# A change to a kernel

A Trainium2 kernel in raw Bass. Each change is traced through the code before it is run; then its result is given, and at the end why.

## The inputs

From the reference program:

~~~python
kernel_name = 'mk_xattn_ffn_d2_seqx_r4_5bd88a'
~~~

The reference program's inputs, by name, type and shape:

~~~text
x: float32 [4, 1024, 256]
ctx_768: float32 [4, 64, 192]
L0_xattn_w_q: float32 [256, 1024]
L0_xattn_w_kv: float32 [192, 2048]
L0_xattn_w_out: float32 [1024, 256]
L0_xattn_b_out: float32 [256]
L0_ffn_w_gate: float32 [768, 256]
L0_ffn_w_up: float32 [768, 256]
L0_ffn_w_down: float32 [256, 768]
L1_xattn_Wq: float32 [256, 1024]
L1_xattn_Wk: float32 [192, 1024]
L1_xattn_Wv: float32 [192, 1024]
L1_xattn_Wo: float32 [1024, 256]
L1_xattn_bo: float32 [256]
L1_xattn_q_down: float32 [256, 32]
L1_xattn_q_up: float32 [32, 1024]
L1_xattn_q_alpha: float32 [1]
L1_xattn_k_down: float32 [192, 32]
L1_xattn_k_up: float32 [32, 1024]
L1_xattn_k_alpha: float32 [1]
L1_xattn_v_down: float32 [192, 32]
L1_xattn_v_up: float32 [32, 1024]
L1_xattn_v_alpha: float32 [1]
L1_xattn_o_down: float32 [1024, 32]
L1_xattn_o_up: float32 [32, 256]
L1_xattn_o_alpha: float32 [1]
L1_xattn_Wk_ipa: float32 [192, 1024]
L1_xattn_Wv_ipa: float32 [192, 1024]
L1_ffn_Wr: float32 [256, 8]
L1_ffn_br: float32 [8]
L1_ffn_W1: float32 [8, 256, 1024]
L1_ffn_b1: float32 [8, 1024]
L1_ffn_W2: float32 [8, 1024, 256]
L1_ffn_b2: float32 [8, 256]
~~~

## The kernel

This version passes the check below. Parts that the changes do not touch are left out, as marked.

~~~python
from contextlib import ExitStack
import concourse.bass as bass
from concourse import mybir
F32 = mybir.dt.float32
I16 = mybir.dt.int16
I32 = mybir.dt.int32
U16 = mybir.dt.uint16
U32 = mybir.dt.uint32
F16 = mybir.dt.float16
ALU = mybir.AluOpType
ACT = mybir.ActivationFunctionType
AX = mybir.AxisListType
RMAX = bass.bass_isa.ReduceOp.max
P = 128
B, S, D = 4, 1024, 256
T = B * S
NT = T // P
DT = D // P
KV, C = 64, 192
C1 = C - P
H, HD = 16, 64
INNER = H * HD
NP = INNER // P
IPA = 4
RANK = 32
FF, QB = 768, 32
FT = FF // P
CH = 512
NC = T // CH
# ... lines 30 to 39 stand in the diff
P_SCALE = 32768.0
MAGIC = 12582912.0
QACT = 32767.0
class Scope:
    taken = []
    def __init__(self, nc, tag):
        self.nc, self.tag, self.ctx = nc, tag, ExitStack()
    def __enter__(self):
        self.ctx.__enter__()
        return self
    def __exit__(self, *a):
        return self.ctx.__exit__(*a)
    def sb(self, name, shape, dt=F32):
        return self.ctx.enter_context(self.nc.sbuf_tensor(f"{self.tag}_{name}", shape, dt))
    def ps(self, name, shape, dt=F32):
        return self.ctx.enter_context(self.nc.psum_tensor(f"{self.tag}_{name}", shape, dt))
    def sem(self, name):
        sem = self.ctx.enter_context(self.nc.semaphore(f"{self.tag}_{name}"))
        self.taken.append(sem)
        return sem
# ... lines 60 to 68 left out
def need(eng, sem, n):
    if not (isinstance(n, int) and n <= 0):
        eng.wait_ge(sem, n)
def in_steps(eng, n, lead, lag, step):
    for k in range(-lead, 4):
        step(k, k % 2)
    with eng.Fori(2, n // 2 - 2, 1) as i:
        for j in range(2):
            step(2 * i + j, j)
    for k in range(n - 4, n + lag):
        step(k, k % 2)
def there(t, n):
    return not isinstance(t, int) or 0 <= t < n
def load(nc, ctx_in, ident, ctxT):
    with Scope(nc, "ld") as s:
        crow = s.sb("crow", [P, 2, C])
        pT = s.ps("pT", [P, 4, P])
        cin = s.sem("cin")
        idz, idr, ctx_t = s.sem("idz"), s.sem("idr"), s.sem("ctx_t")
        block = s.block()
        @block.sync
        def _(sp):
            sp.dma_start(crow[:, :, :], ctx_in.rearrange("(r b) k c -> (b k) r c", r=2)).then_inc(cin, 16)
        @block.gpsimd
        def _(pool):
            nc.gpsimd.memset(ident[:, :], 0.0).then_inc(idz, 1)
            pool.wait_ge(idz, 1)
            nc.gpsimd.affine_select(out=ident[:, :], in_=ident[:, :], compare_op=ALU.not_equal, fill=1.0,
                                    base=0, pattern=[[-1, P]], channel_multiplier=1).then_inc(idr, 1)
        @block.tensor
        def _(pe):
            pe.wait_ge(idr, 1)
            pe.wait_ge(cin, 16)
            for r in range(2):
                nc.tensor.transpose(pT[:, 2 * r, :], crow[:, r, 0:P], ident[:, :])
                last = nc.tensor.transpose(pT[0:C1, 2 * r + 1, :], crow[:, r, P:C], ident[:, :])
            last.then_inc(ctx_t, 1)
        @block.vector
        def _(dve):
            dve.wait_ge(ctx_t, 1)
            for r in range(2):
                nc.vector.tensor_copy(ctxT[:, 0, r * P:(r + 1) * P], pT[:, 2 * r, :])
                nc.vector.tensor_copy(ctxT[0:C1, 1, r * P:(r + 1) * P], pT[0:C1, 2 * r + 1, :])
def prepare_attention(nc, tag, w, ctxT, ident, M, VW, unscale, x=None, x_res=None, stats=None, x_in=()):
    lora = "q_down" in w
    RING = 6
    with Scope(nc, tag) as s:
# ... lines 116 to 120 left out
        if lora:
            wki, wvi = (s.sb(n, [P, 2, INNER]) for n in ("wki", "wvi"))
            down = s.sb("down", [P, 3, 2, RANK])
            odown = s.sb("odown", [P, NP, RANK])
            up = s.sb("up", [RANK, INNER])
# ... lines 126 to 130 left out
        ring = s.ps("ring", [P, RING, CH])
# ... lines 132 to 135 left out
        bound, scale = s.sb("bound", [P, 2]), s.sb("scale", [P, 2])
        block = s.block()
        first, second = [], []
# ... lines 139 to 157 left out
        def _(sp):
            for loads, sem in ((first, early), (second, late)):
                if lora and loads is second:
                    sp.dma_start(up[:, :], w["q_up"]).then_inc(up_in, 16)
                for dst, src in loads:
                    sp.dma_start(dst, src).then_inc(sem, 16)
            for g, sem in enumerate(x_in):
# ... lines 165 to 168 left out
            if lora:
                for n, key in enumerate(("k_up", "v_up")):
                    sp.wait_ge(used, n + 1)
                    sp.dma_start(up[:, :], w[key]).then_inc(up_in, 16)
# ... lines 173 to 179 left out
        def _(pe):
# ... lines 181 to 186 left out
            pe.wait_ge(early, 16 * len(first))
            if lora:
                for i in range(3):
# ... lines 190 to 206 left out
                    pe.sem_inc(used, 1)
# ... lines 208 to 227 left out
            for base, ipa in ((wk, wki if lora else None), (wv, wvi if lora else None)):
                if base is wv:
                    pe.wait_ge(late, 16 * len(second))
                for j in range(NP):
                    b = bank()
                    parts = [(base, 0, KV - IPA), (ipa, KV - IPA, KV)] if lora else [(base, 0, KV)]
# ... lines 234 to 256 left out
        def _(dve):
# ... lines 258 to 262 left out
            dve.wait_ge(early, 16 * len(first))
            if lora:
                nc.vector.tensor_scalar(alpha_r[:, :], alpha[:, :], 1.0 / RANK, None, ALU.mult).then_inc(alpha_s, 1)
                dve.wait_ge(alpha_s, 1)
                for i, wt in enumerate((wq, wk, wv)):
# ... lines 268 to 275 left out
                    for t in range(2):
                        m = rows["qkv"[i]][t]
                        for c in range(2):
                            b = bank()
                            part = wt[0:m, t, c * CH:(c + 1) * CH]
                            nc.vector.scalar_tensor_tensor(out=part, in0=ring[0:m, b, :], scalar=alpha_r[0:m, i:i + 1],
                                                           in1=part, op0=ALU.mult, op1=ALU.add).then_inc(moved, 1)
# ... lines 283 to 285 left out
                for g in range(4):
                    b = bank()
                    part = wo[:, 2 * g:2 * g + 2, :]
                    nc.vector.scalar_tensor_tensor(out=part, in0=ring[:, b, :].rearrange("p (t n) -> p t n", t=2),
                                                   scalar=alpha_r[:, 3:4], in1=part,
                                                   op0=ALU.mult, op1=ALU.add).then_inc(moved, 1)
# ... lines 292 to 314 left out
            def then(ins):
                k[0] += 1
                ins.then_inc(chain, 1)
                dve.wait_ge(chain, k[0])
# ... lines 319 to 327 left out
            dve.sem_inc(sc_r, 1)
            m = 0
            for hi, lo, col in results:
# ... lines 331 to 333 left out
                nc.vector.scalar_tensor_tensor(out=lo, in0=ring[:, b, :].rearrange("p (b n) -> p b n", b=hi.shape[1]),
                                               scalar=scale[:, col:col + 1], in1=hi,
                                               op0=ALU.mult, op1=ALU.subtract).then_inc(moved, 1)
# ... lines 337 to 343 left out
        def _(act):
            act.wait_ge(sc_r, 1)
            for m, (hi, lo, col) in enumerate(results):
                act.wait_ge(made, steps_before + m + 1)
                b = (steps_before + m) % RING
                nc.scalar.activation(hi, ring[:, b, :].rearrange("p (b n) -> p b n", b=hi.shape[1]), ACT.Copy,
                                     scale=scale[:, col:col + 1]).then_inc(hi_r, 1)
def rstd_of(nc, tag, stats, mv, rstd, nmr=None):
    with Scope(nc, tag) as s:
# ... lines 353 to 356 left out
        def _(dve):
# ... lines 358 to 361 left out
            nc.vector.tensor_scalar(ve[:, :], mv[:, :, 1], EPS, None, ALU.add).then_inc(a, 1)
# ... lines 363 to 380 left out
def attention(nc, tag, groups, bias_in, x_res, mv, rstd, nmr, stats, ident, M, VW, unscale, experts_w=None, ssq=None):
# ... lines 382 to 384 left out
    with Scope(nc, tag) as s:
        xn = s.sb("xn", [P, 2, D])
        xnT_hi, xnT_lo = ([s.sb(f"xnT_{n}{j}", [P, DT, P], F16) for j in range(2)] for n in ("hi", "lo"))
# ... lines 388 to 391 left out
        pT_hi, pT_lo = ([s.sb(f"pT_{n}{j}", [P, NP, P], F16) for j in range(2)] for n in ("hi", "lo"))
        bias = s.sb("bias", [P, D])
# ... lines 394 to 396 left out
        ps_y = s.ps("ps_y", [P, CH])
# ... lines 398 to 411 left out
        def _(sp):
            sp.dma_start(bias[:, :], bias_in.unsqueeze(0).to_broadcast([P, D])).then_inc(bias_s, 16)
# ... lines 414 to 428 left out
        def _(pe):
# ... lines 430 to 436 left out
            def scores(t, j):
                pe.wait_ge(xhi_r, t + 1)
                pe.wait_ge(xlo_r, t + 1)
# ... lines 440 to 442 left out
                parts = [(xnT_hi[j], m[0]), (xnT_hi[j], m[1]), (xnT_lo[j], m[0])]
# ... lines 444 to 468 left out
            def step(k, j):
                if there(k + 3, NT):
                    scores(k + 3, (j + 3) % 2)
                if there(k + 4, NT):
                    turn_x(k + 4, j % 2)
                if there(k, NT):
                    turn_probs(k, j)
                if there(k - 1, NT):
                    output(k - 1, (j + 1) % 2)
            in_steps_by(nc.tensor, NT, 4, 1, NS, step)
        @block.scalar
        def _(act):
            def norm(t, j):
                need(act, xT_r, t - 1)
                nc.scalar.activation(xn[:, j, :], tile(x_res, t), ACT.Identity, bias=nmr[:, bass.ds(t, 1)],
                                     scale=rstd[:, bass.ds(t, 1)]).then_inc(xn_r, 1)
            def high_x(t, j):
                act.wait_ge(xT_r, t + 1)
                need(act, sc_r, t - 1)
                nc.scalar.mul(xnT_hi[j][:, :, :], turned(ps_xT), XN_SCALE).then_inc(xhi_r, 1)
# ... lines 489 to 492 left out
            def high_p(t, j):
                need(act, y_r, t - 1)
                for g in range(2):
                    act.wait_ge(pT_r, 2 * t + g + 1)
                    nc.scalar.mul(pT_hi[j][:, 4 * g:4 * g + 4, :], ps_p[:, 4 * g:4 * g + 4, :], P_SCALE).then_inc(phi_r, 1)
            def exps(t, j):
                act.wait_ge(sub_r, t + 1)
                nc.scalar.activation(sc[j][:, :, :], sc[j][:, :, :], ACT.Exp, scale=unscale[:, 0:1]).then_inc(exp_r, 1)
            def squares(t, j):
                act.wait_ge(half_in[j], 16 * (t // 2 + 1))
                act.sem_inc(arrived, 1)
                nc.scalar.activation(half[j][:, :], half[j][:, :], ACT.Square, accum_out=ssq[:, bass.ds(t, 1)]
                                     ).then_inc(ssq_r, 1)
            def step(k, j):
                if there(k + 4, NT):
                    norm(k + 4, j % 2)
                if there(k + 3, NT):
                    take_scores(k + 3, (j + 3) % NS)
                if there(k + 4, NT):
                    high_x(k + 4, j % 2)
                if there(k, NT):
                    high_p(k, j % 2)
                if there(k + 2, NT):
                    exps(k + 2, (j + 2) % NS)
                if experts_w and there(k, NT):
                    squares(k, j % 2)
            in_steps_by(nc.scalar, NT, 4, 0, NS, step)
        @block.vector
        def _(dve):
# ... lines 522 to 526 left out
            def rest_x(t, j):
                dve.wait_ge(xhi_r, t + 1)
                nc.vector.scalar_tensor_tensor(out=xnT_lo[j][:, :, :], in0=turned(ps_xT), scalar=XN_SCALE,
                                               in1=xnT_hi[j][:, :, :], op0=ALU.mult, op1=ALU.subtract).then_inc(xlo_r, 1)
            def rest_p(t, j):
                for g in range(2):
                    dve.wait_ge(phi_r, 2 * t + g + 1)
                    nc.vector.scalar_tensor_tensor(out=pT_lo[j][:, 4 * g:4 * g + 4, :], in0=ps_p[:, 4 * g:4 * g + 4, :],
                                                   scalar=P_SCALE, in1=pT_hi[j][:, 4 * g:4 * g + 4, :],
                                                   op0=ALU.mult, op1=ALU.subtract).then_inc(plo_r, 1)
# ... lines 537 to 544 left out
            def residual(t):
                dve.wait_ge(y_r, t + 1)
                dve.wait_ge(xb_r, t + 1)
                nc.vector.scalar_tensor_tensor(out=tile(x_res, t), in0=ps_y[:, 0:D], scalar=unscale[:, 1:2],
                                               in1=tile(x_res, t), op0=ALU.mult, op1=ALU.add).then_inc(res_r, 1)
# ... lines 550 to 552 left out
            def step(k, j):
                if there(k - 2, NT):
                    residual(k - 2)
                if there(k + 1, NT):
                    sums(k + 1, (j + 1) % NS)
                if there(k - 2, NT):
                    statistics(k - 2)
                if there(k + 1, NT):
                    inverses(k + 1, (j + 1) % NS)
                if there(k + 3, NT):
                    maxima(k + 3, (j + 3) % NS)
                if there(k + 4, NT):
                    rest_x(k + 4, j % 2)
                if there(k, NT):
                    rest_p(k, j % 2)
            in_steps_by(nc.vector, NT, 4, 2, NS, step)
        @block.gpsimd
        def _(pool):
# ... lines 571 to 575 left out
            def subtract(t, j):
# ... lines 577 to 581 left out
            def add_bias(t):
                pool.wait_ge(xn_r, t + 1)
                nc.gpsimd.tensor_tensor(tile(x_res, t), tile(x_res, t), bias[:, :], ALU.add).then_inc(xb_r, 1)
            def step(k, j):
                if there(k + 1, NT):
                    normalise(k + 1, (j + 1) % NS)
                if there(k + 3, NT):
                    subtract(k + 3, (j + 3) % NS)
                if there(k + 4, NT):
                    add_bias(k + 4)
            pool.wait_ge(bias_s, 16)
            in_steps_by(nc.gpsimd, NT, 4, 0, NS, step)
def quantise_weights(nc, w_gate, w_up, w_down, WgT, WuT, WdT, ident):
    NB = FF * D // (P * QB)
    with Scope(nc, "qw") as s:
        w = [s.sb(f"w{i}", [P, NB, QB]) for i in range(3)]
        am, sc, rs = s.sb("am", [P, NB]), s.sb("sc", [P, NB]), s.sb("rs", [P, NB])
        ring = s.ps("ring", [P, 4, CH])
# ... lines 600 to 608 left out
        def _(dve):
            n = [0]
            def then(ins):
                n[0] += 1
                ins.then_inc(c, 1)
                dve.wait_ge(c, n[0])
            for i in range(3):
# ... lines 616 to 623 left out
                nc.vector.tensor_tensor(wi, wi, sc[:, :].unsqueeze(2).to_broadcast(per), ALU.mult).then_inc(ready, 1)
            m = 0
            for i, dst in enumerate((WgT, WuT)):
                for g in range(3):
                    m += 1
                    dve.wait_ge(made, m)
                    nc.vector.tensor_copy(dst[:, :, 2 * g * P:(2 * g + 2) * P],
                                          ring[:, (m - 1) % 4, :].rearrange("p (d n) -> p d n", d=DT)).then_inc(moved, 1)
# ... lines 632 to 653 left out
def quantise_input(nc, x_res, mv, rstd, scale_x, xqT, ident):
    TC = CH // P
    with Scope(nc, "qx") as s:
        xn = [s.sb(f"xn{j}", [P, TC, D]) for j in range(2)]
        am, top, gm, inv = s.sb("am", [P, NC]), s.sb("top", [P, 1]), s.sb("gm", [P, 1]), s.sb("inv", [P, 1])
        ps = [s.ps(f"ps{j}", [P, DT, CH]) for j in range(2)]
        c, xn_r, am_r, top_r, gm_r, t_r, e_r, m_r = (
            s.sem(n) for n in ("c", "xn_r", "am_r", "top_r", "gm_r", "t_r", "e_r", "m_r"))
        block = s.block()
        @block.vector
        def _(dve):
# ... lines 665 to 688 left out
            for n in range(4):
                part = xqT[:, :, n * (T // 4):(n + 1) * (T // 4)]
                nc.vector.tensor_scalar(part, part, inv[:, 0:1], MAGIC, ALU.mult, ALU.add).then_inc(m_r, 1)
# ... lines 692 to 700 left out
        def _(pe):
            def turn(g, j):
# ... lines 703 to 708 left out
                last.then_inc(t_r, 1)
# ... lines 710 to 715 left out
        def _(act):
            with nc.scalar.Fori(0, NC // 2, 1) as i:
                for j in range(2):
                    act.wait_ge(t_r, 2 * i + j + 1)
                    nc.scalar.copy(xqT[:, :, bass.ds((2 * i + j) * CH, CH)], ps[j][:, :, :]).then_inc(e_r, 1)
def gated_mlp(nc, x_res, stats, scale_x, xqT, WgT, WuT, WdT, up_dram, gate):
# ... lines 722 to 724 left out
    with Scope(nc, "gm") as s:
# ... lines 726 to 734 left out
        with Scope(nc, "gu") as z:
# ... lines 736 to 766 left out
            def _(act):
                with nc.scalar.Fori(0, NC, 1) as k:
                    for o in range(FT):
                        act.wait_ge(g_mm, FT * k + o + 1)
                        nc.scalar.activation(gate[:, bass.ds((FT * k + o) * CH, CH)], bank[o][:, :], ACT.Copy,
                                             scale=scale_x[:, 0:1]).then_inc(g_ev, 1)
                def up_half(k, h, first):
# ... lines 774 to 776 left out
                    for i in range(HF):
                        act.wait_ge(u_mm, FT * k + h * HF + i + 1)
                        nc.scalar.activation(stg[h][:, i * CH:(i + 1) * CH], bank[h * HF + i][:, :], ACT.Copy,
                                             scale=scale_x[:, 0:1]).then_inc(u_ev, 1)
                def sigmoid(u, h):
                    act.wait_ge(gq_r, u + 1)
                    nc.scalar.activation(unit(u), gq[h][:, :], ACT.Sigmoid, scale=sc[:, SG:SG + 1]).then_inc(sig_r, 1)
# ... lines 784 to 866 left out
        with Scope(nc, "go") as z:
# ... lines 868 to 882 left out
            def _(act):
                def up_levels(k, h, first):
# ... lines 885 to 888 left out
                    nc.scalar.activation(uf[h], stg[h][:, :], ACT.Copy, scale=sc[:, IU:IU + 1],
                                         bias=MAGIC).then_inc(um_r, 1)
                    act.wait_ge(um_r, u + 1)
                    nc.scalar.activation(uf[h], uf[h], ACT.Copy, bias=-MAGIC).then_inc(uq_r, 1)
# ... lines 893 to 937 left out
        with Scope(nc, "gd") as z:
# ... lines 939 to 948 left out
            def _(act):
                with nc.scalar.Fori(0, NT // 2, 1) as i:
                    for j in range(2):
                        act.wait_ge(ev, 2 * i + j + 1)
                        nc.scalar.copy(tile(x_res, 2 * i + j), new[j]).then_inc(new_c, 1)
            @block.vector
            def _(dve):
                def levels(k, j, first):
                    if not first:
                        dve.wait_ge(mm, TC * (k - 1))
                    nc.vector.tensor_scalar(lv[j], gate[:, bass.ds(k * FT * CH, FT * CH)].rearrange("p (o n) -> p o n", o=FT),
                                            sc[:, IG:IG + 1], MAGIC, ALU.mult, ALU.add).then_inc(o_mg, 1)
                    dve.wait_ge(o_mg, k + 1)
                    nc.vector.tensor_scalar(lv[j], lv[j], MAGIC, None, ALU.subtract).then_inc(o_lv, 1)
                def residual(k, i, first=False):
# ... lines 964 to 967 left out
                    nc.vector.scalar_tensor_tensor(out=new[j], in0=bank[j][:, 0:D], scalar=sc[:, 7:8],
                                                   in1=tile(x_res, t), op0=ALU.mult, op1=ALU.add).then_inc(ev, 1)
# ... lines 970 to 1006 left out
def route(nc, w, b1T, x_res, mv, rstd, ident, w1, w2, ssq, unscale, xs, acc, table):
    TK = 8
# ... lines 1009 to 1011 left out
    with Scope(nc, "rt") as s:
# ... lines 1013 to 1024 left out
        run = s.sb("run", [P, E])
# ... lines 1026 to 1028 left out
        meta = s.sb("meta", [P, TK, 2, 2])
# ... lines 1030 to 1040 left out
        pad = s.sb("pad", [P, ROW])
        ntf, nti, jump = s.sb("ntf", [P, E]), s.sb("nti", [P, E], I32), s.sb("jump", [P, E])
# ... lines 1043 to 1045 left out
        tf = s.sb("tf", [P, 2, NTL])
        cnt = s.sb("cnt", [P, E], I32)
        ps_t = [s.ps(f"ps_t{j}", [P, CH]) for j in range(2)]
        ps_r = [s.ps(f"ps_r{j}", [P, CH]) for j in range(2)]
        ps_c = [s.ps(f"ps_c{j}", [P, CH]) for j in range(2)]
        (r_in, cst, xn_r, t_r, xt_r, sc_mm, sc_r, c, e_r, d_r, b1_t, b1_c, ind_r, rank_mm, cnt_r, padded,
         pay0, pay1, meta_r, acc_in) = (s.sem(n) for n in (
# ... lines 1053 to 1055 left out
        begun, arrived = s.sem("begun"), s.sem("arrived")
# ... lines 1057 to 1061 left out
        def tile(buf, t):
            return buf[:, bass.ds(t, 1), :].rearrange("p a d -> p (a d)")
        def split_half(part, e, m, h):
            return (w1, w2)[m][part][:, bass.ds(e, 1), h * (WN // 2):(h + 1) * (WN // 2)].rearrange("p a n -> p (a n)")
        def walk(eng, tile_step, chunk_step, all_counted=None):
# ... lines 1067 to 1069 left out
            with eng.Fori(1, NK, 1) as c:
# ... lines 1071 to 1078 left out
        def _(sp):
            sp.dma_start(wr[:, :, :], w["L1_ffn_Wr"].rearrange("(t p) e -> p t e", p=P)).then_inc(r_in, 16)
            sp.dma_start(brb[:, :], w["L1_ffn_br"].unsqueeze(0).to_broadcast([P, E])).then_inc(r_in, 16)
            sp.dma_start(b1r[:, :], w["L1_ffn_b1"].rearrange("e (t p) -> (e t) p", p=P)).then_inc(r_in, 16)
            def load_matrix(e, m):
                src = (w["L1_ffn_W1"], w["L1_ffn_W2"])[m]
                rows = src.shape[1] // 2
                for h in range(2):
                    q = 4 * e + 2 * m + h
                    need(sp, wlo_r, q - 3)
                    sp.dma_start(stage[2 * m + h][:, :].rearrange("p (t n) -> p t n", n=src.shape[2]),
                                 src[bass.ds(e, 1), h * rows:(h + 1) * rows, :].rearrange("o (t p) n -> p (o t) n", p=P)
                                 ).then_inc(half_in[2 * m + h], 16)
            for j in range(2):
                load_matrix(0, j)
            with nc.sync.Fori(1, 2, 1) as e:
                for j in range(2):
                    load_matrix(e, j)
            for g in range(B):
                sp.dma_start(acc[g * S:(g + 1) * S, :].rearrange("(p t) d -> p t d", p=P),
                             x_res[:, g * NT // B:(g + 1) * NT // B, :]).then_inc(acc_in, 16)
            with nc.sync.Fori(2, E, 1) as e:
                for j in range(2):
# ... lines 1102 to 1113 stand in the diff
            g = nc.gpsimd
            pool.wait_ge(bm_r, 1)
            g.partition_all_reduce(bmr[:, :, :], bm[:, :, :], P, RMAX).then_inc(bmr_r, 1)
            g.iota(eid[:, :], pattern=[[1, E]], base=0, channel_multiplier=0,
                   allow_small_or_imprecise_dtypes=True).then_inc(cst, 1)
            g.iota(base[:, :], pattern=[[CAP, E]], base=0, channel_multiplier=0,
                   allow_small_or_imprecise_dtypes=True).then_inc(cst, 1)
            g.iota(tid[:, :], pattern=[[1, NTL]], base=0, channel_multiplier=0,
                   allow_small_or_imprecise_dtypes=True).then_inc(cst, 1)
            g.iota(tok[:, :].bitcast(I32), pattern=[[S, B], [1, NT // B]], base=0, channel_multiplier=NT // B).then_inc(cst, 1)
            g.memset(ones[:, :], 1.0).then_inc(cst, 1)
            g.memset(pad[:, 0:ROW - 1], 0.0).then_inc(cst, 1)
            g.iota(pad[:, ROW - 1:ROW].bitcast(I32), pattern=[[0, 1]], base=T, channel_multiplier=1).then_inc(cst, 1)
# ... lines 1127 to 1130 left out
            g.memset(run[:, :], 0.0).then_inc(cst, 1)
            last_row = g.to_reg(E * CAP - 1)
            def send(t, j):
                pool.wait_ge(meta_r, t + 1)
                pool.wait_ge(pay0, t + 1)
                pool.wait_ge(pay1, t + 1)
                pool.sem_inc(begun, 1)
                for k in range(2):
                    g.indirect_dma_start(out=xs[:, :], out_offset=bass.IndirectOffsetOnAxis(ap=row_i[j][:, k:k + 1], axis=0),
                                         in_=pay[j][:, k, :], in_offset=None, bounds_check=last_row,
                                         oob_is_err=True).then_inc(sent[j], 16)
            with g.Fori(0, NT // NB, 1) as i:
# ... lines 1143 to 1147 left out
        def _(pe):
            pe.wait_ge(r_in, 48)
            nc.tensor.transpose(ps_r[0][:, 0:E * HT], b1r[:, :], ident[0:E * HT, 0:E * HT]).then_inc(b1_t, 1)
            pe.wait_ge(b1_c, 1)
            def turn(t, j):
                pe.wait_ge(xn_r, t + 1)
                need(pe, xt_r, t - 1)
                for d in range(DT):
                    last = nc.tensor.transpose(ps_t[j][:, d * P:(d + 1) * P], xn[:, j, d * P:(d + 1) * P], ident[:, :])
                last.then_inc(t_r, 1)
# ... lines 1158 to 1176 left out
        def _(act):
            def copy(t, j):
                act.wait_ge(t_r, t + 1)
                need(act, sc_mm, t - 1)
                nc.scalar.copy(xt[j][:, :, :], ps_t[j][:, 0:D].rearrange("p (d n) -> p d n", d=DT)).then_inc(xt_r, 1)
            def hi(e, m, h):
                act.wait_ge(half_in[2 * m + h], 16 * (e + 1))
                act.sem_inc(arrived, 1)
                nc.scalar.activation(split_half(0, e, m, h), stage[2 * m + h][:, :], ACT.Copy,
                                     scale=wsc[:, m, bass.ds(e, 1)]).then_inc(whi_r, 1)
# ... lines 1187 to 1202 left out
        def _(dve):
# ... lines 1204 to 1211 left out
            def score(t, i):
                dve.wait_ge(sc_mm, t + 1)
                v.tensor_tensor(scores[:, i, :], ps_r[i % 2][:, 0:E], brb[:, :], ALU.add).then_inc(sc_r, 1)
            dve.wait_ge(b1_t, 1)
            v.tensor_copy(b1T[:, :], ps_r[0][:, 0:E * HT]).then_inc(b1_c, 1)
# ... lines 1217 to 1222 left out
            def then(ins):
                n[0] += 1
                ins.then_inc(c, 1)
                dve.wait_ge(c, n[0])
# ... lines 1227 to 1244 left out
            def lo(e, m, h):
                dve.wait_ge(whi_r, 4 * e + 2 * m + h + 1)
                v.scalar_tensor_tensor(out=split_half(1, e, m, h), in0=stage[2 * m + h][:, :],
                                       scalar=wsc[:, m, bass.ds(e, 1)], in1=split_half(0, e, m, h),
                                       op0=ALU.mult, op1=ALU.subtract).then_inc(wlo_r, 1)
            def rows(t, i):
# ... lines 1251 to 1255 left out
                v.tensor_copy(row_i[j][:, :], pos[:, i, :]).then_inc(meta_r, 1)
# ... lines 1257 to 1266 left out
            def chunk_step(c):
# ... lines 1268 to 1271 left out
                def then(ins):
                    k[0] += 1
                    ins.then_inc(link, 1)
                    dve.wait_ge(link, LINKS * c + k[0])
                    dve.sem_inc(linked, 1)
                dve.sem_inc(linked, 1)
# ... lines 1278 to 1280 left out
                v.tensor_tensor(wt[:, 0, :], top[:, :, 1], top[:, :, 0], ALU.subtract).then_inc(d_r, 1)
# ... lines 1282 to 1286 left out
                for n in range(2):
                    last = v.tensor_tensor(oh[:, n, :, :], idf[:, :, n].unsqueeze(2).to_broadcast([P, TK, E]),
                                           eid[:, :].unsqueeze(1).to_broadcast([P, TK, E]), ALU.is_equal)
                then(last)
                v.tensor_tensor(ind[:, :, :], oh[:, 0, :, :], oh[:, 1, :, :], ALU.add).then_inc(ind_r, 1)
                dve.wait_ge(e_r, c + 1)
                dve.sem_inc(linked, 1)
                then(v.tensor_scalar(wt[:, 0, :], wt[:, 1, :], 1.0, None, ALU.add))
                then(v.reciprocal(meta[:, :, 0, 0], wt[:, 0, :]))
                v.tensor_tensor(meta[:, :, 1, 0], wt[:, 1, :], meta[:, :, 0, 0], ALU.mult)
                for n in range(2):
                    v.tensor_copy(meta[:, :, n, 1].bitcast(U32), tok[:, bass.ds(TK * c, TK)])
                dve.wait_ge(rank_mm, 2 * (c + 1))
                dve.sem_inc(linked, 1)
                then(v.tensor_copy(tot[:, :, :], ps_c[1][:, 0:TK * E].rearrange("p (t e) -> p t e", e=E)))
                for e in range(E):
                    last = v.tensor_tensor_scan(incl[:, :, e], ones[:, 0:TK], tot[:, :, e], run[:, e:e + 1],
                                                ALU.mult, ALU.add)
                then(last)
                v.tensor_copy(run[:, :], incl[:, TK - 1, :])
                then(v.tensor_tensor(tot[:, :, :], incl[:, :, :], tot[:, :, :], ALU.subtract))
                then(v.tensor_tensor(tot[:, :, :], ps_c[0][:, 0:TK * E].rearrange("p (t e) -> p t e", e=E), tot[:, :, :],
                                     ALU.add))
                then(v.tensor_tensor(tot[:, :, :], tot[:, :, :], base[:, :].unsqueeze(1).to_broadcast([P, TK, E]), ALU.add))
                for n in range(2):
                    last = v.tensor_tensor(oh[:, n, :, :], oh[:, n, :, :], tot[:, :, :], ALU.mult)
                then(last)
                for n in range(2):
                    last = v.tensor_reduce(posf[:, :, n], oh[:, n, :, :], AX.X, ALU.add)
                then(last)
                then(v.tensor_copy(pos[:, :, :], posf[:, :, :]))
                assert k[0] <= LINKS
                dve.sem_inc(link, LINKS - k[0]) if k[0] < LINKS else None
                if not (isinstance(c, int) and c == 0):
# ... lines 1321 to 1475 stand in the diff
                nc.vector.tensor_copy(hT_hi[j][:, :, :], hT[:, :, :]).then_inc(hhi_r, 1)
                dve.wait_ge(hhi_r, i + 1)
                nc.vector.tensor_tensor(hT_lo[j][:, :, :], hT[:, :, :], hT_hi[j][:, :, :], ALU.subtract).then_inc(hlo_r, 1)
            def weigh(i, j):
                e = look_up(nc.vector, 1, i, E - 1)
# ... lines 1481 to 1523 stand in the diff
        ov = out.rearrange("b s d -> (b s) d")
        block = s.block()
        @block.sync
        def _(sp):
            for g in range(4):
                sp.dma_start(ov[g * T // 4:(g + 1) * T // 4, :], acc[g * T // 4:(g + 1) * T // 4, :]).then_inc(stored, 16)
            sp.wait_ge(stored, 16 * 4)
def program(nc, w, out):
    Scope.taken.clear()
    with Scope(nc, "main") as s:
        x_res = s.sb("x_res", [P, NT, D])
        mv, rstd = s.sb("mv", [P, NT, 2]), s.sb("rstd", [P, NT])
        nmr = s.sb("nmr", [P, NT])
        stats = s.sb("stats", [P, NT, 6])
        ident = s.sb("ident", [P, P])
# ... lines 1539 to 1541 left out
        load(nc, w["ctx_768"], ident, ctxT)
# ... lines 1543 to 1548 left out
        def cross(layer, weights, groups, bias):
            with Scope(nc, f"c{layer}") as z:
                M = [z.sb(f"M{i}", [P, DT, B, INNER], F16) for i in range(2)]
                VW = [z.sb(f"VW{i}", [P, B, NP, D], F16) for i in range(2)]
                unscale = z.sb("unscale", [P, 2])
                if layer == 0:
                    prepare_attention(nc, "pa0", weights, ctxT, ident, M, VW, unscale, w["x"], x_res, stats, x_in)
                else:
                    prepare_attention(nc, "pa1", weights, ctxT, ident, M, VW, unscale)
                rstd_of(nc, f"r{layer}", stats, mv, rstd, nmr)
                attention(nc, f"at{layer}", groups, bias, x_res, mv, rstd, nmr, stats, ident, M, VW, unscale,
# ... lines 1560 to 1562 left out
        with Scope(nc, "f") as z:
            WgT, WuT = z.sb("WgT", [P, DT, FF]), z.sb("WuT", [P, DT, FF])
            WdT = z.sb("WdT", [P, FT, D])
            xqT = z.sb("xqT", [P, DT, T])
            scale_x = z.sb("scale_x", [P, 1])
            quantise_weights(nc, w["L0_ffn_w_gate"], w["L0_ffn_w_up"], w["L0_ffn_w_down"], WgT, WuT, WdT, ident)
            rstd_of(nc, "r2", stats, mv, rstd)
            quantise_input(nc, x_res, mv, rstd, scale_x, xqT, ident)
            gate = z.sb("gate", [P, NC * FT * CH])
            up_dram = nc.dram_tensor("up_scratch", (2 * NC, P, FT // 2 * CH), F32, kind="Internal").ap()
            gated_mlp(nc, x_res, stats, scale_x, xqT, WgT, WuT, WdT, up_dram, gate)
        clear_semaphores(nc, Scope.taken)
        cross(1, l1, [(0, KV - IPA), (KV - IPA, KV)], w["L1_xattn_bo"])
        with Scope(nc, "e") as z:
            w1 = [z.sb(f"w1_{n}", [P, E, WN], F16) for n in ("hi", "lo")]
            w2 = [z.sb(f"w2_{n}", [P, E, WN], F16) for n in ("hi", "lo")]
# ... lines 1579 to 1589 stand in the diff
    import concourse.bacc as bacc
    from concourse.bass_utils import run_bass_kernel_spmd
    nc = bacc.Bacc("TRN2", target_bir_lowering=False, num_devices=1)
    arrays, aps = {}, {}
    for name, a in inputs.items():
        a = np.ascontiguousarray(a)
        arrays[f"in_{name}"] = a
        aps[name] = nc.dram_tensor(f"in_{name}", a.shape, mybir.dt.from_np(a.dtype), kind="ExternalInput").ap()
    out = nc.dram_tensor("out_0", (B, S, D), F32, kind="ExternalOutput").ap()
    program(nc, aps, out)
    r = run_bass_kernel_spmd(nc, [arrays], core_ids=[0])
    return r.results[0]["out_0"]
~~~

## The check

Each version is built for the chip and then run in the instruction-level simulator with its race detector on. The run must end, and the outputs must be finite and agree with the reference within bounds. A version can fail by a data race, a semaphore race, a deadlock, NaN or inf, wrong values, a read of memory that it has not written, or a refusal by the build. The simulator fills memory that was never written with NaN and refuses most reads of bytes that still belong to an earlier tile.

## Change 1, to the kernel above

~~~diff
--- before.py
+++ after.py
@@ -30,10 +30,10 @@
 E, HID = 8, 1024
 HT = HID // P
 WN = D * HID // P
-CAP = T + P
+TR = 2 * P
+CAP = T + TR
 ROW = D + 2
-NTL = (2 * T + E * (P - 1)) // P + 1
-NTL += NTL % 2
+NTL = (2 * T + E * (TR - 1)) // TR
 EPS = 1e-5
 EXPONENT = 0x7F800000
 XN_SCALE = 1024.0
@@ -1102,12 +1102,14 @@
                     load_matrix(e, j)
             sp.wait_ge(cst, CONSTS)
             sp.dma_start(acc[T:T + P, :], pad[:, 0:D]).then_inc(acc_in, 16)
-            sp.dma_start(xs[E * CAP:E * CAP + P, :], pad[:, :]).then_inc(padded, 16)
+            for q in range(TR // P):
+                sp.dma_start(xs[E * CAP + q * P:E * CAP + (q + 1) * P, :], pad[:, :]).then_inc(padded, 16)
             sp.wait_ge(cnt_r, 1)
             for e in range(E):
                 n = nc.sync.value_load(cnt[0:1, e:e + 1], min_val=0, max_val=T)
-                sp.dma_start(xs[bass.ds(n + e * CAP, P), :], pad[:, :]).then_inc(padded, 16)
-            sp.wait_ge(padded, 16 * (E + 1))
+                for q in range(TR // P):
+                    sp.dma_start(xs[bass.ds(n + (e * CAP + q * P), P), :], pad[:, :]).then_inc(padded, 16)
+            sp.wait_ge(padded, 16 * (E + 1) * (TR // P))
             sp.wait_ge(acc_in, 16 * 5)
         @block.gpsimd
         def _(pool):
@@ -1321,155 +1323,146 @@
                     for j in range(NB):
                         dve.wait_ge(sent[j], 32 * TK // NB * c)
             walk(v, tile_step, chunk_step, lambda: v.tensor_copy(cnt[:, :], run[:, :]).then_inc(cnt_r, 1))
-            then(v.tensor_scalar(nti[:, :], run[:, :], float(P - 1), None, ALU.add))
-            then(v.tensor_scalar(nti[:, :], nti[:, :], 7, None, ALU.logical_shift_right))
+            then(v.tensor_scalar(nti[:, :], run[:, :], float(TR - 1), None, ALU.add))
+            then(v.tensor_scalar(nti[:, :], nti[:, :], 8, None, ALU.logical_shift_right))
             then(v.tensor_copy(ntf[:, :], nti[:, :]))
             then(v.tensor_tensor_scan(cum[:, :], ones[:, 0:E], ntf[:, :], 0.0, ALU.mult, ALU.add))
-            v.tensor_scalar(jump[:, :], ntf[:, :], -1.0, float(CAP // P), ALU.mult, ALU.add)
+            v.tensor_scalar(jump[:, :], ntf[:, :], -1.0, float(CAP // TR), ALU.mult, ALU.add)
             then(v.tensor_tensor(ge[:, :, :], tid[:, :].unsqueeze(2).to_broadcast([P, NTL, E]),
                                  cum[:, :].unsqueeze(1).to_broadcast([P, NTL, E]), ALU.is_ge))
             then(v.tensor_reduce(tf[:, 1, :], ge[:, :, :], AX.X, ALU.add))
             then(v.tensor_tensor(ge[:, :, :], ge[:, :, :], jump[:, :].unsqueeze(1).to_broadcast([P, NTL, E]), ALU.mult))
             then(v.tensor_reduce(tf[:, 0, :], ge[:, :, :], AX.X, ALU.add))
             then(v.tensor_tensor(tf[:, 0, :], tf[:, 0, :], tid[:, :], ALU.add))
-            v.tensor_scalar(table[:, 0, :], tf[:, 0, :], float(E * CAP // P), None, ALU.min)
+            v.tensor_scalar(table[:, 0, :], tf[:, 0, :], float(E * CAP // TR), None, ALU.min)
             v.tensor_scalar(table[:, 1, :], tf[:, 1, :], float(E - 1), None, ALU.min)
-def experts(nc, b2, b1T, w1, w2, unscale, ident, xs, acc, table):
+def experts(nc, b2, b1T, x_res, w1, w2, unscale, ident, xs, acc, table):
+    Q = TR // P
     with Scope(nc, "ex") as s:
-        row = [s.sb(f"row{j}", [P, ROW]) for j in range(2)]
-        meta = [s.sb(f"meta{j}", [P, 2]) for j in range(2)]
-        mt = [s.sb(f"mt{j}", [P, 2]) for j in range(2)]
-        xT = s.sb("xT", [P, DT, P])
-        xT_hi, xT_lo = ([s.sb(f"xT_{n}{j}", [P, DT, P], F16) for j in range(2)] for n in ("hi", "lo"))
-        h = [s.sb(f"h{j}", [P, HID]) for j in range(2)]
-        hT = s.sb("hT", [P, HT, P])
-        hT_hi, hT_lo = ([s.sb(f"hT_{n}{j}", [P, HT, P], F16) for j in range(2)] for n in ("hi", "lo"))
-        yb = [s.sb(f"yb{j}", [P, D]) for j in range(2)]
-        yo = [s.sb(f"yo{j}", [P, D]) for j in range(2)]
-        b2s = s.sb("b2s", [P, E, D])
-        ps_t = s.ps("ps_t", [P, CH])
-        ps_h = [s.ps(f"ps_h{j}", [P, HID]) for j in range(2)]
-        ps_u = s.ps("ps_u", [P, HT, P])
-        ps_y = s.ps("ps_y", [P, CH])
-        b2_in, t_r, xf_r, xhi_r, xlo_r, h_mm, h_r, u_r, hf_r, hhi_r, hlo_r, y_mm, meta_r, mt_r, yb_r, yo_r, added = (
-            s.sem(n) for n in ("b2_in", "t_r", "xf_r", "xhi_r", "xlo_r", "h_mm", "h_r", "u_r", "hf_r", "hhi_r", "hlo_r",
+        row = [s.sb(f"row{j}", [P, Q, ROW]) for j in range(2)]
+        meta = [s.sb(f"meta{j}", [P, Q, 2]) for j in range(2)]
+        mt = [s.sb(f"mt{j}", [P, Q, 2]) for j in range(2)]
+        xT_hi, xT_lo = ([s.sb(f"xT_{n}{j}", [P, DT, TR], F16) for j in range(2)] for n in ("hi", "lo"))
+        hT = s.sb("hT", [P, HT, TR])
+        hT_hi, hT_lo = ([s.sb(f"hT_{n}{j}", [P, HT, TR], F16) for j in range(2)] for n in ("hi", "lo"))
+        yb = s.sb("yb", [P, Q, D])
+        yo = [s.sb(f"yo{j}", [P, Q, D]) for j in range(2)]
+        b2s = x_res[:, 0:E, :]
+        ps_t = s.ps("ps_t", [P, DT, TR])
+        ps_h = s.ps("ps_h", [P, HT, TR])
+        ps_y = [s.ps(f"ps_y{j}", [P, Q, D]) for j in range(2)]
+        b2_in, t_r, xhi_r, xlo_r, h_mm, hf_r, hhi_r, hlo_r, y_mm, meta_r, mt_r, yb_r, yo_r, added = (
+            s.sem(n) for n in ("b2_in", "t_r", "xhi_r", "xlo_r", "h_mm", "hf_r", "hhi_r", "hlo_r",
                                "y_mm", "meta_r", "mt_r", "yb_r", "yo_r", "added"))
         row_in = [s.sem(f"row_in{j}") for j in range(2)]
         begun, turned = s.sem("begun"), s.sem("turned")
         block = s.block()
         def look_up(eng, what, i, top):
             return eng.value_load(table[0:1, what, bass.ds(i, 1)], min_val=0, max_val=top)
-        def flat(ps):
-            return ps[:, 0:D].rearrange("p (d n) -> p d n", d=DT)
+        def in_pairs(eng, lead, lag, step):
+            odd = NTL % 2
+            for k in range(-lead, 4 + odd):
+                step(k, k % 2)
+            with eng.Fori(2, NTL // 2 - 2, 1) as i:
+                for j in range(2):
+                    step(2 * i + (j + odd), (j + odd) % 2)
+            for k in range(NTL - 4, NTL + lag):
+                step(k, k % 2)
         @block.sync
         def _(sp):
-            def load(i, j, first):
-                r = look_up(nc.sync, 0, i, E * CAP // P)
-                if not first:
-                    sp.wait_ge(t_r, i - 1)
-                    sp.wait_ge(meta_r, i - 1)
-                sp.dma_start(row[j][:, :], xs[bass.ds(r * P, P), :]).then_inc(row_in[j], 16)
-            load(0, 0, True)
-            load(1, 1, True)
-            sp.dma_start(b2s[:, :, :], b2.unsqueeze(0).to_broadcast([P, E, D])).then_inc(b2_in, 16)
-            with nc.sync.Fori(1, NTL // 2, 1) as m:
-                for j in range(2):
-                    load(2 * m + j, j, False)
+            def load(i, j):
+                r = look_up(nc.sync, 0, i, E * CAP // TR)
+                need(sp, t_r, i - 1)
+                need(sp, meta_r, i - 1)
+                sp.dma_start(row[j][:, :, :], xs[bass.ds(r * TR, TR), :].rearrange("(q p) d -> p q d", p=P)
+                             ).then_inc(row_in[j], 16)
+            def step(k, j):
+                if there(k + 3, NTL):
+                    load(k + 3, (j + 1) % 2)
+            load(0, 0)
+            sp.dma_start(b2s, b2.unsqueeze(0).to_broadcast([P, E, D])).then_inc(b2_in, 16)
+            in_pairs(nc.sync, 2, 0, step)
         @block.tensor
         def _(pe):
             def turn_x(i, j):
                 pe.wait_ge(row_in[j], 16 * (i // 2 + 1))
-                need(pe, xf_r, i)
-                need(pe, xhi_r, i)
+                need(pe, xlo_r, i)
                 for d in range(DT):
-                    last = nc.tensor.transpose(ps_t[:, d * P:(d + 1) * P], row[j][:, d * P:(d + 1) * P], ident[:, :])
+                    for q in range(Q):
+                        last = nc.tensor.transpose(ps_t[:, d, q * P:(q + 1) * P], row[j][:, q, d * P:(d + 1) * P], ident[:, :])
                 last.then_inc(t_r, 1)
             def up(i, j):
                 e = look_up(nc.tensor, 1, i, E - 1)
-                need(pe, xhi_r, i + 1)
-                need(pe, xlo_r, i + 1)
-                need(pe, h_r, i - 1)
+                pe.wait_ge(xhi_r, i + 1)
+                pe.wait_ge(xlo_r, i + 1)
                 whi, wlo = (x[:, :, :].rearrange("p e n -> p (e n)") for x in w1)
-                parts = [(xT_hi[j], whi), (xT_hi[j], wlo), (xT_lo[j], whi)]
-                for c in range(2):
-                    for n, (d, (a, b)) in enumerate((d, p) for d in range(DT) for p in parts):
-                        last = nc.tensor.matmul(ps_h[j][:, c * CH:(c + 1) * CH], a[:, d, :],
-                                                b[:, bass.ds(e * WN + d * HID + c * CH, CH)],
-                                                start=(n == 0), stop=(n == 3 * DT - 1))
-                last.then_inc(h_mm, 1)
-            def turn_h(i, j):
-                need(pe, h_r, i + 1)
                 for g in range(2):
                     need(pe, hf_r, 2 * (i - 1) + g + 1)
                     for n in range(4 * g, 4 * g + 4):
-                        last = nc.tensor.transpose(ps_u[:, n, :], h[j][:, n * P:(n + 1) * P], ident[:, :])
-                    last.then_inc(u_r, 1)
+                        m = 0
+                        for d in range(DT):
+                            for a, b in ((whi, xT_hi[j]), (whi, xT_lo[j]), (wlo, xT_hi[j])):
+                                last = nc.tensor.matmul(ps_h[:, n, :], a[:, bass.ds(e * WN + d * HID + n * P, P)], b[:, d, :],
+                                                        start=(m == 0), stop=(m == 3 * DT - 1))
+                                m += 1
+                    last.then_inc(h_mm, 1)
             def down(i, j):
                 e = look_up(nc.tensor, 1, i, E - 1)
-                need(pe, hhi_r, i + 1)
-                need(pe, hlo_r, i + 1)
-                need(pe, yb_r, i)
+                pe.wait_ge(hhi_r, i + 1)
+                pe.wait_ge(hlo_r, i + 1)
+                need(pe, yb_r, i - 1)
                 whi, wlo = (x[:, :, :].rearrange("p e n -> p (e n)") for x in w2)
-                for n in range(HT):
-                    for m, (a, b) in enumerate(((hT_hi[j], whi), (hT_hi[j], wlo), (hT_lo[j], whi))):
-                        last = nc.tensor.matmul(ps_y[:, 0:D], a[:, n, :], b[:, bass.ds(e * WN + n * D, D)],
-                                                start=(n == 0 and m == 0), stop=(n == HT - 1 and m == 2))
+                for q in range(Q):
+                    for n in range(HT):
+                        for m, (a, b) in enumerate(((hT_hi[j], whi), (hT_hi[j], wlo), (hT_lo[j], whi))):
+                            last = nc.tensor.matmul(ps_y[j][:, q, :], a[:, n, q * P:(q + 1) * P],
+                                                    b[:, bass.ds(e * WN + n * D, D)],
+                                                    start=(n == 0 and m == 0), stop=(n == HT - 1 and m == 2))
                 last.then_inc(y_mm, 1)
             def step(k, j):
                 if there(k + 1, NTL):
-                    up(k + 1, 1 - j)
+                    up(k + 1, (j + 1) % 2)
                 if there(k + 2, NTL):
                     turn_x(k + 2, j)
                 if there(k, NTL):
-                    turn_h(k, j)
-                if there(k - 1, NTL):
-                    down(k - 1, 1 - j)
-            in_steps(nc.tensor, NTL, 2, 1, step)
+                    down(k, j)
+            in_pairs(nc.tensor, 2, 0, step)
         @block.scalar
         def _(act):
-            def split_x(i, j):
+            def high_x(i, j):
                 act.wait_ge(t_r, i + 1)
-                need(act, xlo_r, i)
-                nc.scalar.mul(xT[:, :, :], flat(ps_t), XN_SCALE).then_inc(xf_r, 1)
-                need(act, h_mm, i - 1)
-                nc.scalar.mul(xT_hi[j][:, :, :], flat(ps_t), XN_SCALE).then_inc(xhi_r, 1)
+                need(act, h_mm, 2 * (i - 1))
+                nc.scalar.mul(xT_hi[j][:, :, :], ps_t[:, :, :], XN_SCALE).then_inc(xhi_r, 1)
             def relu(i, j):
                 e = look_up(nc.scalar, 1, i, E - 1)
-                need(act, hlo_r, i)
                 for g in range(2):
-                    act.wait_ge(u_r, 2 * i + g + 1)
+                    act.wait_ge(h_mm, 2 * i + g + 1)
+                    need(act, hlo_r, i)
                     act.sem_inc(turned, 1)
                     for n in range(4 * g, 4 * g + 4):
-                        last = nc.scalar.activation(hT[:, n, :], ps_u[:, n, :], ACT.Relu,
-                                                    bias=b1T[:, bass.ds(e * HT + n, 1)])
+                        last = nc.scalar.activation(hT[:, n, :], ps_h[:, n, :], ACT.Relu,
+                                                    bias=b1T[:, bass.ds(e * HT + n, 1)], scale=unscale[:, 0, bass.ds(e, 1)])
                     last.then_inc(hf_r, 1)
             def step(k, j):
+                if there(k + 1, NTL):
+                    relu(k + 1, (j + 1) % 2)
                 if there(k + 2, NTL):
-                    split_x(k + 2, j)
-                if there(k, NTL):
-                    relu(k, j)
-            in_steps(nc.scalar, NTL, 2, 0, step)
+                    high_x(k + 2, j)
+            in_pairs(nc.scalar, 2, 0, step)
         @block.vector
         def _(dve):
-            def take_h(i, j):
-                e = look_up(nc.vector, 1, i, E - 1)
-                dve.wait_ge(h_mm, i + 1)
-                need(dve, u_r, 2 * (i - 1))
-                nc.vector.tensor_scalar(h[j][:, :], ps_h[j][:, :], unscale[:, 0, bass.ds(e, 1)], None,
-                                        ALU.mult).then_inc(h_r, 1)
             def take_meta(i, j):
                 dve.wait_ge(row_in[j], 16 * (i // 2 + 1))
                 need(dve, mt_r, i - 1)
-                nc.vector.tensor_copy(meta[j][:, :], row[j][:, D:ROW]).then_inc(meta_r, 1)
+                nc.vector.tensor_copy(meta[j][:, :, :], row[j][:, :, D:ROW]).then_inc(meta_r, 1)
             def keep_meta(i, j):
-                need(dve, added, 16 * (i - 1))
+                need(dve, added, 16 * Q * (i - 1))
                 dve.wait_ge(meta_r, i + 1)
-                nc.vector.tensor_copy(mt[j][:, :], meta[j][:, :]).then_inc(mt_r, 1)
+                nc.vector.tensor_copy(mt[j][:, :, :], meta[j][:, :, :]).then_inc(mt_r, 1)
             def rest_x(i, j):
-                dve.wait_ge(xf_r, i + 1)
                 dve.wait_ge(xhi_r, i + 1)
-                need(dve, h_mm, i - 1)
-                nc.vector.tensor_tensor(xT_lo[j][:, :, :], xT[:, :, :], xT_hi[j][:, :, :], ALU.subtract).then_inc(xlo_r, 1)
+                nc.vector.scalar_tensor_tensor(out=xT_lo[j][:, :, :], in0=ps_t[:, :, :], scalar=XN_SCALE,
+                                               in1=xT_hi[j][:, :, :], op0=ALU.mult, op1=ALU.subtract).then_inc(xlo_r, 1)
             def split_h(i, j):
                 dve.wait_ge(hf_r, 2 * i + 2)
                 need(dve, y_mm, i - 1)
@@ -1481,43 +1474,39 @@
                 if isinstance(i, int) and i == 0:
                     dve.wait_ge(b2_in, 16)
                 dve.wait_ge(y_mm, i + 1)
-                nc.vector.scalar_tensor_tensor(out=yb[j][:, :], in0=ps_y[:, 0:D], scalar=unscale[:, 1, bass.ds(e, 1)],
-                                               in1=b2s[:, bass.ds(e, 1), :].rearrange("p a d -> p (a d)"),
+                need(dve, yo_r, i)
+                nc.vector.scalar_tensor_tensor(out=yb[:, :, :], in0=ps_y[j][:, :, :], scalar=unscale[:, 1, bass.ds(e, 1)],
+                                               in1=b2s[:, bass.ds(e, 1), :].to_broadcast([P, Q, D]),
                                                op0=ALU.mult, op1=ALU.add).then_inc(yb_r, 1)
                 dve.wait_ge(yb_r, i + 1)
                 dve.wait_ge(mt_r, i + 1)
-                nc.vector.tensor_scalar(yo[j][:, :], yb[j][:, :], mt[j][:, 0:1], None, ALU.mult).then_inc(yo_r, 1)
+                nc.vector.tensor_tensor(yo[j][:, :, :], yb[:, :, :], mt[j][:, :, 0:1].to_broadcast([P, Q, D]),
+                                        ALU.mult).then_inc(yo_r, 1)
             def step(k, j):
-                if there(k - 2, NTL):
-                    weigh(k - 2, j)
                 if there(k - 1, NTL):
-                    keep_meta(k - 1, 1 - j)
+                    weigh(k - 1, (j + 1) % 2)
+                if there(k, NTL):
+                    keep_meta(k, j)
                 if there(k + 1, NTL):
-                    take_h(k + 1, 1 - j)
-                    take_meta(k + 1, 1 - j)
+                    take_meta(k + 1, (j + 1) % 2)
+                    split_h(k + 1, (j + 1) % 2)
                 if there(k + 2, NTL):
                     rest_x(k + 2, j)
-                if there(k, NTL):
-                    split_h(k, j)
-            in_steps(nc.vector, NTL, 2, 2, step)
+            in_pairs(nc.vector, 2, 1, step)
         @block.gpsimd
         def _(pool):
             last_row = nc.gpsimd.to_reg(T + P - 1)
-            def add(i, j, first):
+            def add(i, j):
                 pool.wait_ge(yo_r, i + 1)
-                if not first:
-                    pool.wait_ge(added, 16 * i)
+                need(pool, added, 16 * Q * i)
                 pool.sem_inc(begun, 1)
-                nc.gpsimd.indirect_dma_start(out=acc[:, :],
-                                             out_offset=bass.IndirectOffsetOnAxis(ap=mt[j][:, 1:2].bitcast(U32), axis=0),
-                                             in_=yo[j][:, :], in_offset=None, bounds_check=last_row, oob_is_err=True,
-                                             compute_op=ALU.add).then_inc(added, 16)
-            add(0, 0, True)
-            add(1, 1, False)
-            with nc.gpsimd.Fori(1, NTL // 2, 1) as m:
-                for j in range(2):
-                    add(2 * m + j, j, False)
-            pool.wait_ge(added, 16 * NTL)
+                for q in range(Q):
+                    nc.gpsimd.indirect_dma_start(out=acc[:, :],
+                                                 out_offset=bass.IndirectOffsetOnAxis(ap=mt[j][:, q, 1:2].bitcast(U32), axis=0),
+                                                 in_=yo[j][:, q, :], in_offset=None, bounds_check=last_row, oob_is_err=True,
+                                                 compute_op=ALU.add).then_inc(added, 16)
+            in_pairs(nc.gpsimd, 0, 0, add)
+            pool.wait_ge(added, 16 * Q * NTL)
 def store_acc(nc, acc, out):
     with Scope(nc, "sa") as s:
         stored = s.sem("stored")
@@ -1579,11 +1568,11 @@
             b1T = z.sb("b1T", [P, E * HT])
             unscale = z.sb("unscale", [P, 2, E])
             table = z.sb("table", [P, 2, NTL], I32)
-            xs = nc.dram_tensor("xs", (E * CAP + P, ROW), F32, kind="Internal").ap()
+            xs = nc.dram_tensor("xs", (E * CAP + TR, ROW), F32, kind="Internal").ap()
             acc = nc.dram_tensor("acc", (T + P, D), F32, kind="Internal").ap()
             rstd_of(nc, "r4", stats, mv, rstd)
             route(nc, w, b1T, x_res, mv, rstd, ident, w1, w2, ssq, unscale, xs, acc, table)
-            experts(nc, w["L1_ffn_b2"], b1T, w1, w2, unscale, ident, xs, acc, table)
+            experts(nc, w["L1_ffn_b2"], b1T, x_res, w1, w2, unscale, ident, xs, acc, table)
             store_acc(nc, acc, out)
 def kernel(**inputs):
     import numpy as np
~~~

### Trace

1. Hunks in the diff's order.
- Constants: `TR = 256`, `CAP = T + TR = 4352`, `NTL = (8192 + 8*255)//256 = 39`, now odd.
- `route`, sync: `pad` is written twice per place, and `padded` is awaited at `16*9*2 = 288`.
- `route`, vector: shift 8, `CAP // TR`, and the limits of `table`.
- `experts` allocations: wider `row`, `meta`, `mt`, `xT_*`, `hT*`, `yo`; single `yb`; `b2s` inside `x_res`; new `ps_t`, `ps_h`, `ps_y[2]`.
- `in_pairs`; sync `load`; tensor `turn_x`, `up` (weights stationary), `down`; scalar `high_x`, `relu`; vector `take_meta` to `weigh`; gpsimd `add` with two scatters per tile.
- `program`: `xs` has `E*CAP + TR` rows; `x_res` is passed on.

2. Table arithmetic. Tiles needed are the sum of ceil(n_e/256), at most floor(10232/256) = 39. `CAP // TR` = 17 exactly, and `E * CAP // TR` = 136. Past the total, tf = tid + 136 - total >= 136, clipped to 136. Row 136*256 = 34816, plus 256 gives 35072, the size of `xs`. This closes.

3. Are all rows read from `xs` written? Expert e reads up to ceil(n/256)*256 <= n + 255 rows, and the two pads cover n to n+255. The end n + 255 <= 4351 stays inside the region. The experts' pads start after `cnt_r`, and 18 DMAs, the filler's two included, times 16 is 288. The filler tile 136 is covered by its two pads. Closed by `sp.wait_ge(padded, ...)`.

4. `in_pairs` with odd = 1 and lead 2: static k = -2..4. The loop i = 2..16 gives k = 2i+1 and 2i+2, so 5..34. Tail k = 35..38, plus 39 for vector with lag 1. Slots are (j+1)%2: k=5 gives 1, k=6 gives 0. In the loop k+3 is at most 37. gpsimd runs 0..4, 5..34, 35..38. No tile is missed or repeated.

5. Sync. `load(0)`, then k=-2 gives `load(1, 1)`, k=-1 gives `load(2, 0)`, and k=35 gives tile 38. `load(2)` waits for `t_r` 1 and `meta_r` 1, so tile 0 has been transposed and its meta copied. Only one load per `row_in[j]` is in flight, because reload needs both readers. The `(q p) d -> p q d` rearrangement is on the DRAM side, and the SBUF side keeps partitions in dim 0.

6. Does `b2s` overwrite live `x_res`? The copies from `x_res` to `acc` count on `acc_in`, and `sp.wait_ge(acc_in, 16 * 5)` holds them before `route` ends. `experts` has no other use of `x_res`. `weigh(0)` waits for `b2_in`. Closed.

7. PSUM. `ps_t` is 2 KiB, `ps_h` 8 KiB, `ps_y` 2 x 2 KiB: seven banks. In `ps_h` two n share a bank, and g=0 uses two banks while g=1 uses the other two. Does the start for n=1 harm n=0? The Trainium skill's PSUM page says the first matmul clears bits, not data; n=0 has finished all six matmuls, so its data stays. The same holds for q=0 and q=1 in `ps_y[j]`. PE refills half g only after `hf_r` reaches 2(i-1)+g+1, so ACT has left those banks. `ps_t` is refilled after `xlo_r >= i`; `rest_x` itself waits for `xhi_r`, so ACT and DVE do not meet there.

8. Operand reuse. `high_x(i)` waits for `h_mm` 2(i-1): for i=2 this is 2, tile 0 complete. `xT_lo` inherits that through `xhi_r`. `relu` waits for `hlo_r >= i` before overwriting `hT`. `split_h(i)` waits for `y_mm >= i-1`. `down(i)` waits for `yb_r >= i-1`, tile i-2 for the same bank. `yb` is protected by `need(dve, yo_r, i)`, and its read by `yb_r`.

9. Values. `up` gives hidden units on partitions n*128+p and tokens on the free dimension. `b1T[:, e*HT+n]` has the same layout. ACTIVATE computes func(scale*in+bias), so Relu(unscale*h + b1) matches the old chain. `unscale` stems from an all-partition maximum (`bmr`), though its final line is left out; the old use on token partitions needs a uniform value as well.

10. Deadlock? k=-2: PE transposes 0, ACT high 0, DVE rest 0. k=-1: PE `up(0)`, `turn_x(1)`; ACT `relu(0)`, `high_x(1)`; DVE `take_meta(0)` releases `load(2)`, then `split_h(0)`, `rest_x(1)`. k=0: PE `up(1)`, `turn_x(2)`, `down(0)`. k=1: DVE `weigh(0)` needs `y_mm` 1, and `keep_meta(1)` needs 0. k=2: `keep_meta(2)` needs `added` 32, from tile 0, whose `yo` exists. Middle k=20: `weigh(19)` needs `down(19)`, whose `hlo_r` 20 came at DVE k=18. The last `weigh(38)` is at k=39. No cycle.

11. Space. `experts` takes row 4128, meta and mt 64, xT 4096, hT 8192, halves 16384, yb 2048, yo 4096: 39008 bytes against about 37936 before. The growth is about 1 KiB. Lines 1539 to 1541 are left out, so no exact total can be formed.

12. `added`. Tile i waits for 32*i, and only its own two DMAs are then in flight. Every waited value is a full sum over both, so partial increments cannot meet it. `mt[j]` and `yo[j]` are rewritten only after `added` 32(i-1). Closed.

13. Can the two scatters of one tile touch one row of `acc`? Real tokens occur once per expert, so they do not collide. The pad rows carry `base=T, channel_multiplier=1`, and the same `pad` is copied for q=0 and q=1. In the filler tile 136, q=0 names T..T+127 and q=1 names T..T+127 again. In a partial tile with n%256 = 50, q=0 partitions 50..127 name T..T+77, and q=1 partitions 50..127 name them too. A filler tile is not needed; any expert count whose remainder is 1 to 127 does it.

14. What orders those scatters? `need(pool, added, 16 * Q * i)` stands before the q loop, and nothing stands between q=0 and q=1. The removed code waited for `added` before each DMA. The Trainium skill's DMA page says an accumulate reads its destination and writes later, that nothing holds the bytes, and that one queue does not order two DMAs. So both read and write `acc[T+r]` unordered. The added values are zero there (weight 0) and the rows are never stored, so the output stays right; the fault is the race alone.

15. Does `send` show that such pairs are tolerated? Its two scatters go to distinct rows of `xs`, so it does not: it only shows that a whole-tensor overlap is not reported. Whether the detector follows indirect rows into DRAM is not printed.

16. Weighing. All slots, banks, counts and bounds close. The one fault is the pair of unordered accumulating DMAs on rows T..T+127, which filler or short tiles meet on every schedule. It cannot give wrong values. The forecast is a data race on `acc`, with doubt about whether indirect rows are tracked.

Verdict before the run: it fails with a data race (chance of passing: 47 in 100).

### Result

The version failed with a data race.

~~~text
RaceCondition: Single-core race (core 0)
READ(acc) without proper synchronization with prior op WRITE(acc) that updates ex_added to 240, but this READ only waited on ex_added >= 224 since its last clear or decrement (32 increments before that are not counted). Both are SDMA packets (numbered per (queue, engine) ring, over the whole run, in the order their producers registered them): prior is packet #78 on SWDGE queue 0 (qPoolDynamic) engine 0; current is packet #79 on SWDGE queue 0 (qPoolDynamic) engine 0: same ring (engine 0), but no packet from #78 up to (not including) #79 carries DMB, and a bit on the later packet itself orders n [cut]
Prior Instruction I-13834 :  PL DMACopy out=[dt.float32@acc_set:[[256, 4224], [1, 256]]] in=[dt.float32@ex_yo1_set:[[512, 128], [1, 256]], dt.uint32@ex_mt1_set+1:[[4, 128], [1, 1]], R[Pool_val_4223_13792]] queue=qPoolDynamic mode=Copy oob_is_err=True cce_op=AluOpType.add single_packet=False ant_dge_precooked=False  update:S[ex_added]+=16
Current Instruction I-13835 :  PL DMACopy out=[dt.float32@acc_set:[[256, 4224], [1, 256]]] in=[dt.float32@ex_yo1_set+256:[[512, 128], [1, 256]], dt.uint32@ex_mt1_set+3:[[4, 128], [1, 1]], R[Pool_val_4223_13792]] queue=qPoolDynamic mode=Copy oob_is_err=True cce_op=AluOpType.add single_packet=False ant_dge_precooked=False  update:S[ex_added]+=16
~~~

## Trying a fix

Steps 13 and 14 found it: 240 is 16 * 15, tile 7's q=0 scatter, and 224 is 32 * 7, the only count awaited before q=1. The message is cut after "orders n". The repair waits inside the q loop; distinct pad rows would need larger `acc`.

~~~diff
--- before.py
+++ after.py
@@ -1499,7 +1499,7 @@
             def add(i, j):
                 pool.wait_ge(yo_r, i + 1)
-                need(pool, added, 16 * Q * i)
-                pool.sem_inc(begun, 1)
                 for q in range(Q):
+                    need(pool, added, 16 * Q * i + 16 * q)
+                    pool.sem_inc(begun, 1)
                     nc.gpsimd.indirect_dma_start(out=acc[:, :],
                                                  out_offset=bass.IndirectOffsetOnAxis(ap=mt[j][:, q, 1:2].bitcast(U32), axis=0),
~~~

Each scatter now waits for 16 times the number of earlier scatters, so tile 7 waits for 224 and then 240. Totals and the final wait for 1248 stay unchanged, and `keep_meta` still waits for full tiles. The wait for the q=0 scatter depends on nothing later, so no cycle arises. `begun` now rises to 78 and has no printed waiter. The remaining risk is a fault in later tiles that the race hid. Chance of passing: 90 in 100.

The patched version passed the check.

The run passed, so the race on `acc` is gone and no hidden fault showed in the simulator; the patched version was not run on a chip. The patch cures the fault and gives up the overlap of a tile's two scatters. In the cause, 224 is not "the only count awaited before q=1": `pool.wait_ge(yo_r, i + 1)` is awaited too. It is the only one on `added`.

## Why change 1 failed

Within one ring a later read is not ordered after an earlier write, and nothing is ordered across engines. The Trainium skill's DMA page adds that an accumulate reads its destination and writes it later, with nothing holding the bytes. Before the change each tile made one scatter, and every one after `add(0, 0, True)` waited for the full count of those before it.

On a chip the overlap is just as unordered, but by the code it touches only rows from T on, adds zeros (the pad weight is 0), and `store_acc` never reads those rows. The outputs would not be harmed (not run).

The trace in hindsight. The forecast was right, and steps 13 and 14 decided it. One slip is in step 14: "The removed code waited for `added` before each DMA". It waited before each except the first, `add(0, 0, True)`, which had nothing before it. Step 15's doubt, whether indirect rows in DRAM are followed, is settled in part: the message shows that indirect accesses to `acc` are checked. That the checker follows single rows is only likely, from tiles 0 to 6 going unreported. Step 9 leaned on the left-out final line of `unscale`, and step 11 could form no exact total; the patched version passed with both as they were.

To carry over. When one tile's accumulating indirect DMA is split into several, check whether two pieces can name the same destination row, padding rows included. Where they can, the later piece must be ordered after the completion of the earlier one, as the patch does with a wait for its full completion count.
